# A change to a kernel

A Trainium2 kernel in raw Bass. Each change is traced through the code before it is run; then its result is given, and at the end why.

## The inputs

From the reference program:

~~~python
kernel_name = 'mk_conv_seq_d1_conv_nchw128_3d322e'
~~~

The reference program's inputs, by name, type and shape:

~~~text
x: float32 [32, 128, 56, 56]
L0_conv_w1: float32 [128, 128, 3, 3]
L0_conv_alpha1: float32 [1]
L0_conv_gamma1: float32 [128]
L0_conv_beta1: float32 [128]
L0_conv_w2: float32 [128, 128, 3, 3]
L0_conv_alpha2: float32 [1]
L0_conv_gamma2: float32 [128]
L0_conv_beta2: float32 [128]
~~~

## The kernel

This version passes the check below. Parts that the changes do not touch are left out, as marked.

~~~python
from contextlib import ExitStack
import concourse.bass as bass
import numpy as np
from concourse import mybir
F32 = mybir.dt.float32
F32R = mybir.dt.float32r
BF16 = mybir.dt.bfloat16
ALU = mybir.AluOpType
ACT = mybir.ActivationFunctionType
BN_EPS = 1e-5
Q_MIN, Q_MAX = -4.0, 3.0
ROUND = 12582912.0
SCALE = 24.0
SLOTS = 10
XBUFS = 7
ARENA_XBUFS = 6
KEPT = 4
HALVED = 2
def residual_block(nc, x, w1, alpha1, gamma1, beta1, w2, alpha2, gamma2, beta2, out):
    IMAGES, C, H, W = x.shape
    TAPS = w1.shape[2] * w1.shape[3]
    PIX = H * W
    GROUPS = 2
    G_TILES = 5
    TILES = GROUPS * G_TILES
    WINO = 4 * TILES
    N = TILES * W
    CHUNKS = [(40, 48), (48, 56)]
    NC = len(CHUNKS)
    PITCH = W + 1
    N_RUN = TILES * PITCH
    N_SIZE = (N_RUN + 7) // 8 * 8
    LEAD = 1
    M = 6
    PAIRS = M // 2
    QUAD = 4
    M_BANK = [2, 4, 6, 0, 4, 6]
    CHUNK_BANK = [2, 3]
    D_ROWS = H - WINO + 1
    D_PLANE = LEAD + D_ROWS * PITCH + 1
    P_PLANE = (LEAD + 2 * TILES * PITCH + 7) // 8 * 8
    D_SIZE = (D_PLANE + 7) // 8 * 8
    RELU_PARTS = [(WINO - 1, H), (0, WINO - 1)]
    NR = len(RELU_PARTS)
    SUMS = TAPS + 12
    WEIGHTS = TAPS + 15
    M_WEIGHT = [12, 15, 18, 21, 9, 6]
    NSQ = 3
    SUM_COLS = 4 + NC + 4
    COLS = SUM_COLS + NSQ
    SPILL = IMAGES - SLOTS
    STEPS = 2 * IMAGES
    AHEAD = 3
    PADS = 2 * (2 * PAIRS + 2) + 2
    LSQ_G = float(np.float32(1.0) / np.sqrt(np.float32(float(C * C * TAPS) * Q_MAX)))
    assert C == 128 and CHUNKS[0][0] == WINO and CHUNKS[-1][1] == H and SLOTS % 2 == 0 and SPILL % 2 == 0
    xi = x.rearrange("b c h w -> b c (h w)")
    oi = out.rearrange("b c h w -> b c (h w)")
    y1_dram = nc.dram_tensor("conv1_spill", (SPILL, C, PIX), F32, kind="Internal").ap()
    y2_dram = nc.dram_tensor("conv2_spill", (SPILL, C, PIX), F32, kind="Internal").ap()
    with ExitStack() as ctx:
        def sb(name, shape, dt):
            return ctx.enter_context(nc.sbuf_tensor(name, shape, dt))
        def sem(name):
            return ctx.enter_context(nc.semaphore(name))
        slots = sb("slots", [C, SLOTS, W + PIX], F32)
        AT_W, AT_D = 0, PIX
        AT_QP = AT_D + 2 * D_SIZE + 2 * N_SIZE
        AT_V = AT_QP + 6 * N
        AT_P = AT_V + M * N
        TEMPS = AT_P + 2 * PAIRS * P_PLANE
        XBUF_AT = [AT_W, AT_QP + 6 * N - PIX, AT_V, AT_D, AT_P, TEMPS - PIX]
# ... lines 73 to 77 left out
        def placed(name, n, dt, start):
            return nc.alloc_sbuf_tensor_at(name, [C, n], dt, offset=base + start * 4)
# ... lines 80 to 82 left out
        wT = [w1T, nc.alloc_sbuf_tensor_at("w2T", [C, WEIGHTS, C], F32R, offset=w2_base)]
# ... lines 84 to 89 left out
        m1, m3 = (placed(name, N_RUN, F32, AT_D + 2 * D_SIZE + k * N_SIZE) for k, name in enumerate(("m1", "m3")))
        d1, s1 = (placed(name, N_RUN, F32, TEMPS + k * N_SIZE) for k, name in enumerate(("d1", "s1")))
# ... lines 92 to 105 left out
        psum = ctx.enter_context(nc.psum_tensor("conv_psum", [C, 8, 512], F32))
# ... lines 107 to 136 left out
        m_done = sem("m_done")
        outer_done = sem("outer_done")
        outer_rows_ready = sem("outer_rows_ready")
        m_copied = sem("m_copied")
        sums_ready = sem("sums_ready")
        rows_ready = sem("rows_ready")
        chunk_done = sem("chunk_done")
        evac_done = sem("evac_done")
# ... lines 145 to 155 left out
        SR = 6
        RR = 4
        OR = 4
        OD = 2
        def slot(p, r0=0, r1=H):
            a, b = (r0 + 1) * W, (r1 + 1) * W
            if isinstance(p, int):
                return slots[:, p % SLOTS, a:b]
            return slots[:, bass.ds(p % SLOTS, 1), a:b].rearrange("c s n -> c (s n)")
        def every_fourth(p, r0):
            return slot(p, 0, WINO).rearrange("c (g r four w) -> c g r four w", g=GROUPS, four=4, w=W)[:, :, :, r0, :]
        def outer_two(p):
            rows = slot(p, 0, WINO).rearrange("c (r four w) -> c r four w", four=4, w=W)
            return rows[:, :, 0:4:3, :]
        def two_of_four(p, r0, first):
            rows = slot(p, r0, r0 + WINO).rearrange("c (r n) -> c r n", n=4 * W)
            return rows[:, :, first * W:(first + 2) * W]
        def dram_image(t, i):
            if isinstance(i, int):
                return t[i]
            return t[bass.ds(i, 1)].rearrange("b c n -> c (b n)")
        def rows_of(ap):
            return ap.rearrange("c (r w) -> c r w", w=W)
        def window(plane, r0, r1):
            at = LEAD + r0 * PITCH
            return plane[:, at:at + (r1 - r0) * PITCH].rearrange("c (r w) -> c r w", w=PITCH)[:, :, 0:W]
        def run_length(rows):
            return (rows * PITCH - 1 + 1) // 2 * 2
        def run(plane, r0, r1, shift):
            at = LEAD + r0 * PITCH + shift
            return plane[:, at:at + run_length(r1 - r0)]
        def bank_run(bank, rows):
            return psum[:, bank, 0:run_length(rows)]
        def bank_rows(bank, rows):
            at = bank * 512 - min(bank, 1)
            flat = psum.rearrange("c b n -> c (b n)")[:, at:at + rows * PITCH]
            col = min(bank, 1)
            return flat.rearrange("c (r w) -> c r w", w=PITCH)[:, :, col:col + W]
        def group_rows(bank):
            return psum[:, bank:bank + GROUPS, 0:G_TILES * PITCH].rearrange("c g (r w) -> c g r w", w=PITCH)[:, :, :, 0:W]
        G_RUN = run_length(G_TILES)
        def group_runs(bank):
            return psum[:, bank:bank + GROUPS, 0:G_RUN]
        def grouped(ap):
            return ap.rearrange("c (g n) -> c g n", g=GROUPS)[:, :, 0:G_RUN]
        def rows_in_group(ap, grp):
            return ap[:, grp * G_TILES * PITCH:(grp + 1) * G_TILES * PITCH].rearrange(
                "c (r w) -> c r w", w=PITCH)[:, :, 0:W]
        def pair_window(half, k):
            return window(v_plane[half][k], 0, 2 * TILES)
        def pair_rows(k):
            return rows_of(v_rows[:, 2 * k * N:2 * (k + 1) * N])
        W_LOTS = [[(0, 8), (8, 9), (9, 17), (17, SUMS)], [(0, 8), (8, 16), (16, SUMS)]]
        W_BANK = [[0, 1, 4, 5], [2, 3, 0]]
        EXPLICIT = 10
        TAKES = 6
        def w_bank(k, h):
            return psum[:, W_BANK[k][h], :].bitcast(BF16)
        def clip_taps(k):
            return nc.vector.tensor_scalar(w_raw[k], w_raw[k], tiny[:, 2 + k:3 + k], Q_MAX, ALU.mult, ALU.min)
        def round_taps(k):
            return nc.vector.tensor_scalar(w_raw[k], w_raw[k], Q_MIN, ROUND, ALU.max, ALU.add)
        def integer_taps(k):
            return nc.vector.tensor_scalar(w_int[k][:, 0:TAPS * C].rearrange("o (t c) -> o c t", t=TAPS),
                                           w_raw[k].rearrange("o (c t) -> o c t", t=TAPS),
                                           ROUND, None, ALU.subtract)
        SUM_OPS = 6
        def sum_taps(k, n):
            g0, g1, g2 = (w_int[k][:, kh * 3 * C:(kh + 1) * 3 * C] for kh in range(3))
            a, b, c, d = (w_int[k][:, (TAPS + 3 * j) * C:(TAPS + 3 * j + 3) * C] for j in range(4))
            out, in0, scalar, in1 = ((b, g2, 1.0, g0), (d, g2, 4.0, g0), (a, g1, 1.0, b), (b, g1, -1.0, b),
                                     (c, g1, 2.0, d), (d, g1, -2.0, d))[n]
            return nc.vector.scalar_tensor_tensor(out=out, in0=in0, scalar=scalar, in1=in1, op0=ALU.mult, op1=ALU.add)
        TURN = SLOTS - KEPT
        FINAL = ([(2 * SPILL + q, (2 * SPILL + q) % IMAGES, None) for q in range(TURN)]
                 + [(2 * SPILL + k % TURN, (SPILL + k) % IMAGES, k) for k in range(SPILL)]
                 + [(2 * SPILL + q, (2 * SPILL + q) % IMAGES, None) for q in range(TURN, SLOTS)])
        def parts_of(j):
            return [(0, H)] if j < IMAGES - HALVED else [(0, H // 2), (H // 2, H)]
        PARTS_BEFORE = [sum(len(parts_of(i)) for i in range(j)) for j in range(IMAGES + 1)]
        def stored(j):
            return out_stored[j % XBUFS], 16 * sum(len(parts_of(i)) for i in range(j % XBUFS, j + 1, XBUFS))
        block = ctx.enter_context(nc.Block())
        @block.sync
        def _(sp):
            def squared_through(g):
                sp.wait_ge(squared, g * NSQ + (NSQ + 1))
# ... lines 243 to 246 left out
            top = (WINO - 1) * W
            sp.dma_start(slot(0, WINO - 1, H), xi[0, :, top:PIX]).then_inc(x0_rest_landed, 16)
            sp.dma_start(slot(0, 0, WINO - 1), xi[0, :, 0:top]).then_inc(x0_top_landed, 16)
            sp.dma_start(slot(1), xi[1]).then_inc(x_landed[1], 16)
            sp.dma_start(w_raw[1], w2.rearrange("o c a b -> o (c a b)")).then_inc(w_landed[1], 16)
            sp.dma_start(slot(2), xi[2]).then_inc(x_landed[0], 16)
            def phase1_load(m, b, old=None, lot=None):
                sp.wait_ge(qp_ready, (m - 2) * 2 + 2)
                if isinstance(m, int) and m == SLOTS - 2:
                    sp.wait_ge(wT_ready, TAKES)
                if isinstance(m, int) and m == SLOTS - 1:
                    sp.wait_ge(w_int_ready[1], 1)
                if old is not None:
                    squared_through(old)
                    sp.wait_ge(y1_stored[b], lot * 16 + 16)
                sp.dma_start(slot(m), dram_image(xi, m)).then_inc(x_landed[b], 16)
            def phase1_store(k, b, lot):
                squared_through(k)
                if not (isinstance(lot, int) and lot == 0):
                    sp.wait_ge(y1_stored[b], lot * 16)
                sp.dma_start(dram_image(y1_dram, k), slot(k)).then_inc(y1_stored[b], 16)
            FIRST = SLOTS - AHEAD
            for k in range(FIRST):
# ... lines 270 to 281 left out
            def phase2_load(m, b, old, lot):
                sp.wait_ge(relu_ready, (m - 2) * NR + NR)
                squared_through(old + IMAGES)
                sp.wait_ge(y2_stored[b], lot * 16 + 16)
                sp.dma_start(slot(m + SPILL), dram_image(y1_dram, old)).then_inc(y1_landed[b], 16)
            def phase2_store(k, b, lot):
                squared_through(k + IMAGES)
                if not (isinstance(lot, int) and lot == 0):
                    sp.wait_ge(y2_stored[b], lot * 16)
                sp.dma_start(dram_image(y2_dram, k), slot(k + SPILL)).then_inc(y2_stored[b], 16)
            for k in range(FIRST):
                phase2_store(k, k % 2, k // 2)
# ... lines 294 to 301 left out
            def load_residual(j):
                sp.dma_start(xbuf[j % XBUFS], xi[FINAL[j][1]]).then_inc(res_landed[j % XBUFS], 16)
            def load_y2(j):
                sp.wait_ge(*stored(j - TURN))
                sp.dma_start(slot(FINAL[j][0]), y2_dram[FINAL[j][2]]).then_inc(y2_landed[j % XBUFS], 16)
            sp.wait_ge(m_done, IMAGES * QUAD + 1)
            load_residual(0)
            sp.wait_ge(v_ready, STEPS * PAIRS)
            load_residual(1)
            for k in range(PAIRS):
                sp.wait_ge(lo_ready[k], STEPS)
            load_residual(2)
            sp.wait_ge(chunk_done, STEPS * NC)
            sp.wait_ge(sums_ready, STEPS * SR - 2)
            load_residual(3)
            sp.wait_ge(m_done, STEPS * QUAD)
            load_residual(4)
            for b in range(2):
                sp.wait_ge(y2_stored[b], 16 * (SPILL // 2))
            sp.wait_ge(outer_done, STEPS * OD)
            load_residual(5)
            load_residual(6)
# ... lines 324 to 332 left out
        def _(pool):
# ... lines 334 to 345 left out
            def lo_of_pair(g, k):
                pool.wait_ge(hi_ready[k], g + 1)
                nc.gpsimd.tensor_tensor(pair_window(1, k), pair_rows(k), pair_window(0, k).bitcast(F32),
                                        ALU.subtract).then_inc(lo_ready[k], 1)
            pool.wait_ge(half_ready, 1)
            for k in range(2):
# ... lines 352 to 361 left out
        def _(act):
            for k, v in enumerate((gamma1, beta1, gamma2, beta2)):
                act.dma_start(gb[:, k:k + 1], v.rearrange("(c n) -> c n", n=1)).then_inc(small_landed, 16)
            def take(k, h, first, end, plane, scale):
                n = end - first
                nc.scalar.activation(wT[k][:, first:end, :],
                                     w_bank(k, h)[:, plane * C:(plane + n) * C].rearrange("c (t o) -> c t o", o=C),
                                     ACT.Copy, scale=scale).then_inc(wT_ready, 1)
            def take_w1():
                act.wait_ge(transposed, 1)
                take(0, 0, 0, 8, 0, SCALE)
                act.wait_ge(transposed, 2)
                take(0, 1, 8, 9, 0, SCALE)
                take(0, 0, 9, 12, 0, SCALE / 4)
                act.wait_ge(transposed, 3)
                take(0, 2, 12, 18, 0, -SCALE / 6)
                take(0, 2, 18, 20, 6, SCALE / 24)
                act.wait_ge(transposed, 4)
                take(0, 3, 20, 24, 0, SCALE / 24)
            def take_w2(h):
                act.wait_ge(transposed, len(W_LOTS[0]) + h + 1)
                if h == 0:
                    take(1, 0, 0, 8, 0, SCALE)
                    take(1, 0, 9, 12, 0, SCALE / 4)
                if h == 1:
                    take(1, 1, 8, 9, 0, SCALE)
                    take(1, 1, 12, 18, 1, -SCALE / 6)
                    take(1, 1, 18, 19, 7, SCALE / 24)
                if h == 2:
                    take(1, 2, 19, 24, 0, SCALE / 24)
            def hi_pair(g, k):
                act.wait_ge(v_ready, g * PAIRS + (k + 1))
                if not (isinstance(g, int) and g == 0):
                    if k < 2:
                        act.wait_ge(m_done, g * QUAD + (2 * k + 2 - QUAD))
                    else:
                        act.wait_ge(outer_done, g * OD)
                nc.scalar.copy(pair_window(0, k), pair_rows(k)).then_inc(hi_ready[k], 1)
            def hi_direct(g, p):
                if not (isinstance(g, int) and g == 0):
                    act.wait_ge(chunk_done, g * NC)
                nc.scalar.copy(window(d_plane[0], 0, D_ROWS),
                               rows_of(slot(p + SLOTS, WINO - 1))).then_inc(direct_hi_ready, 1)
            def take_m(g, j):
                if not (isinstance(g, int) and g == 0):
                    act.wait_ge(sums_ready, g * SR + (2 * j + 2 - SR))
                act.wait_ge(m_done, g * QUAD + (2 * j + 1))
                nc.scalar.copy(grouped((m1, m3)[j][:, :]), group_runs(M_BANK[2 * j])).then_inc(m_copied, 1)
            def take_chunk(g, p, b, j):
                r0, r1 = CHUNKS[j]
                col = 4 + j
                act.wait_ge(chunk_done, g * NC + (j + 1))
                nc.scalar.activation(rows_of(slot(p + SLOTS, r0, r1)), bank_rows(CHUNK_BANK[j], r1 - r0), ACT.Identity,
                                     accum_out=sums[b][:, col:col + 1]).then_inc(evac_done, 1)
            def square(g, p, b, phase, part, last=False):
                order = g * NSQ + (-1, 1, 2 if last else 3)[part]
                if part == 0 and isinstance(g, int) and g % IMAGES == 0:
                    order = g * NSQ
                if not (isinstance(order, int) and order == 0):
                    act.wait_ge(squared, order)
                if part == 0:
                    act.wait_ge(evac_done, g * NC + NC)
                    y, n = slot(p + 2 * SLOTS, WINO, H), (H - WINO) * W
                    into = squares[:, 0:n]
                elif part == 1:
                    act.wait_ge(rows_ready, g * RR + RR)
                    y, n = two_of_four(p + SLOTS, 0, 1), 2 * N
                    into = squares[:, 0:n].rearrange("c (r n) -> c r n", n=2 * W)
                else:
                    act.wait_ge(outer_rows_ready, g * OR + OR)
                    y, n = outer_two(p + SLOTS), 2 * N
                    into = squares[:, 0:n].rearrange("c (r two w) -> c r two w", two=2, w=W)
                col = SUM_COLS + part
                nc.scalar.activation(into, y, ACT.Square,
                                     bias=minus_shift[:, phase:phase + 1],
                                     accum_out=sums[b][:, col:col + 1]).then_inc(squared, 1)
            def relu(m, part):
                y = slot(m + SPILL, *RELU_PARTS[part])
                nc.scalar.activation(y, y, ACT.Relu, bias=affine[:, 0, 1:2],
                                     scale=affine[:, 0, 0:1]).then_inc(relu_ready, 1)
            def step(g, p, b, phase, first=False, last=False, input_ready=None, relu_next=None):
                take_m(g, 0)
                hi_pair(g, 2)
                if not last:
                    hi_pair(g + 1, 0)
                take_m(g, 1)
                if not first:
                    square(g - 1, p + (SLOTS - 1), 1 - b, phase, 2)
                if not last:
                    hi_pair(g + 1, 1)
                if relu_next is not None:
                    relu_next()
                if not last:
                    if not first:
                        act.wait_ge(totalled, g)
                    take_chunk(g + 1, p + 1, 1 - b, 0)
                square(g, p, b, phase, 1)
                if not last:
                    take_chunk(g + 1, p + 1, 1 - b, 1)
                    if input_ready is not None:
                        input_ready()
                        hi_direct(g + 2, p + 2)
                    square(g + 1, p + 1, 1 - b, phase, 0)
                if last:
                    square(g, p, b, phase, 2, last=True)
            def phase1(n, b, lot, **kind):
                def x_ready():
                    act.wait_ge(x_landed[b], lot * 16 + 16)
                step(n, n, b, 0, input_ready=x_ready, **kind)
# ... lines 471 to 474 left out
            hi_pair(0, 1)
            for j in range(NC):
                take_chunk(0, 0, 0, j)
            act.wait_ge(x_landed[1], 16)
            hi_direct(1, 1)
            act.wait_ge(shift_ready, 1)
            square(0, 0, 0, 0, 0)
            phase1(0, 0, 0, first=True)
            phase1(1, 1, 1)
            with act.Fori(1, (IMAGES - 2) // 2) as i:
# ... lines 485 to 488 left out
            for h in range(3):
                take_w2(h)
            def phase2(m, b, first=False, last=False, landed=None, more=True):
                def relu_next():
                    if landed is not None:
                        act.wait_ge(y1_landed[b], landed * 16)
                    for part in range(NR):
                        relu(m + 2, part)
                def relu_over():
                    act.wait_ge(relu_ready, m * NR + 3 * NR)
                step(m + IMAGES, m + SPILL, b, 1, first, last, relu_over if more else None,
                     relu_next if more else None)
# ... lines 501 to 526 left out
            for j, (p, image, _) in enumerate(FINAL):
                for n, (r0, r1) in enumerate(parts_of(j)):
# ... lines 529 to 533 left out
                    if j >= XBUFS and n == 0:
                        act.wait_ge(*stored(j - XBUFS))
                    act.dma_start(oi[image][:, r0 * W:r1 * W], z).then_inc(out_stored[j % XBUFS], 16)
        @block.vector
        def _(dve):
            steps = [0]
            def link(ins):
                steps[0] += 1
                ins.then_inc(dve_step, 1)
                dve.wait_ge(dve_step, steps[0])
# ... lines 544 to 552 left out
            link(nc.vector.tensor_tensor(alpha_squared[:, :], alpha[:, :], alpha[:, :], ALU.mult))
            def stt(out, in0, scalar, in1):
                return nc.vector.scalar_tensor_tensor(out=out, in0=in0, scalar=scalar, in1=in1,
                                                      op0=ALU.mult, op1=ALU.add)
            def at_least(semaphore, count):
                if not (isinstance(count, int) and count == 0):
                    dve.wait_ge(semaphore, count)
            def q_of(j, n=1):
                return q_rows[:, :].rearrange("c (i f) -> c i f", f=4 * W)[:, :, j * W:(j + n) * W]
            def p_of(j):
                return p_rows[:, :].rearrange("c (i f) -> c i f", f=2 * W)[:, :, j * W:(j + 1) * W]
            def make_front(g, p, between=None):
                v = [rows_of(v_rows[:, k * N:(k + 1) * N]) for k in range(M)]
                at_least(v_ready, g * PAIRS)
                stt(q_rows[:, :], slot(p, -1, WINO - 1), -4.0, slot(p, 1, WINO + 1)).then_inc(qp_ready, 1)
                dve.wait_ge(qp_ready, g * 2 + 1)
                at_least(lo_ready[0], g)
                nc.vector.tensor_tensor(v[0], q_of(2), q_of(1), ALU.add)
                nc.vector.tensor_tensor(v[1], q_of(2), q_of(1), ALU.subtract).then_inc(v_ready, 1)
                if between is not None:
                    between()
                nc.vector.tensor_tensor(p_rows[:, :].rearrange("c (i f) -> c i f", f=2 * W), two_of_four(p, 0, 2),
                                        two_of_four(p, 0, 0), ALU.subtract).then_inc(qp_ready, 1)
                dve.wait_ge(qp_ready, g * 2 + 2)
                at_least(lo_ready[1], g)
                stt(v[2], p_of(0), 2.0, p_of(1))
                stt(v[3], p_of(0), -2.0, p_of(1)).then_inc(v_ready, 1)
            def make_outer(g):
                at_least(lo_ready[2], g)
                both = v_rows[:, 4 * N:6 * N].rearrange("c (two r w) -> c r two w", two=2, w=W)
                q4 = q_rows[:, :].rearrange("c (i four w) -> c i four w", four=4, w=W)
                nc.vector.tensor_tensor(both, q4[:, :, 2:4, :], q4[:, :, 0:2, :], ALU.subtract).then_inc(v_ready, 1)
            def lo_direct(g, p):
                dve.wait_ge(direct_hi_ready, g + 1)
                nc.vector.tensor_tensor(window(d_plane[1], 0, D_ROWS), rows_of(slot(p, WINO - 1)),
                                        window(d_plane[0], 0, D_ROWS).bitcast(F32),
                                        ALU.subtract).then_inc(direct_lo_ready, 1)
            m2, m3_banks, m4 = (group_runs(M_BANK[k]) for k in (1, 2, 3))
            d, s = grouped(d1[:, :]), grouped(s1[:, :])
            def first_difference(g):
                at_least(outer_rows_ready, g * OR)
                dve.wait_ge(m_copied, g * 2 + 1)
                dve.wait_ge(m_done, g * QUAD + 2)
                nc.vector.tensor_tensor(d, grouped(m1[:, :]), m2, ALU.subtract).then_inc(sums_ready, 1)
                nc.vector.tensor_tensor(s, grouped(m1[:, :]), m2, ALU.add).then_inc(sums_ready, 1)
            def second_difference(g):
                dve.wait_ge(m_copied, g * 2 + 2)
                dve.wait_ge(m_done, g * QUAD + 4)
                nc.vector.tensor_tensor(m3_banks, grouped(m3[:, :]), m4, ALU.subtract).then_inc(sums_ready, 1)
                dve.wait_ge(sums_ready, g * SR + 3)
                nc.vector.tensor_tensor(m4, grouped(m3[:, :]), m4, ALU.add).then_inc(sums_ready, 1)
            def row(g, p, b, r, bank, scalar, in1, ready):
                for grp in range(GROUPS):
                    col = r + grp * (4 + NC)
                    in0 = psum[:, bank + grp, 0:G_TILES * PITCH].rearrange("c (r w) -> c r w", w=PITCH)[:, :, 0:W]
                    nc.vector.scalar_tensor_tensor(out=every_fourth(p, r)[:, grp, :, :], in0=in0, scalar=scalar,
                                                   in1=rows_in_group(in1, grp), op0=ALU.mult, op1=ALU.add,
                                                   accum_out=sums[b][:, col:col + 1]).then_inc(ready, 1)
            def inner_rows(g, p, b):
                row(g, p, b, 1, M_BANK[2], 2.0, d1, rows_ready)
                dve.wait_ge(sums_ready, g * SR + 4)
                row(g, p, b, 2, M_BANK[3], 4.0, s1, rows_ready)
                dve.wait_ge(rows_ready, g * RR + RR)
                stt(s, m4, 1.0, s).then_inc(sums_ready, 1)
                stt(d, m3_banks, 8.0, d).then_inc(sums_ready, 1)
            def outer_row(g, p, b, j):
                dve.wait_ge(outer_done, g * OD + (j + 1))
                dve.wait_ge(sums_ready, g * SR + (SR - 1 + j))
                row(g, p, b, (0, 3)[j], M_BANK[QUAD + j], 1.0, (s1, d1)[j], outer_rows_ready)
            def add_totals(g, b, phase, last=False):
                dve.wait_ge(squared, g * NSQ + (NSQ if last else NSQ + 1))
                at_least(totalled, g)
                nc.vector.tensor_tensor(totals[:, phase, :], totals[:, phase, :], sums[b][:, :],
                                        ALU.add).then_inc(totalled, 1)
            def find_shift(g, phase):
                dve.wait_ge(evac_done, g * NC + NC)
                link(nc.vector.reduce_sum(tiny[:, 13:14], sums[0][:, 4:4 + NC], mybir.AxisListType.X))
                nc.vector.tensor_scalar(minus_shift[:, phase:phase + 1], tiny[:, 13:14], -1.0 / ((H - WINO) * W), None,
                                        ALU.mult).then_inc(shift_ready, 1)
            def step(g, p, b, phase, first=False, last=False, input_ready=None):
                first_difference(g)
                second_difference(g)
                inner_rows(g, p, b)
                if not first and not last:
                    add_totals(g - 1, 1 - b, phase)
                if not last:
                    make_outer(g + 1)
                if input_ready is not None:
                    input_ready()
                    make_front(g + 2, p + 2, lambda: outer_row(g, p, b, 0))
                    lo_direct(g + 2, p + 2)
                else:
                    outer_row(g, p, b, 0)
                outer_row(g, p, b, 1)
                if last:
                    add_totals(g - 1, 1 - b, phase)
            def batchnorm_affine(phase):
# ... lines 650 to 655 left out
                link(nc.vector.reduce_sum(total, totals[:, phase, 0:SUM_COLS], mybir.AxisListType.X))
                link(nc.vector.tensor_scalar(off, total, 1.0 / n, minus_shift[:, phase:phase + 1], ALU.mult, ALU.add))
                link(nc.vector.tensor_scalar(t, off, off, None, ALU.mult))
                link(nc.vector.reduce_sum(squares_total, totals[:, phase, SUM_COLS:COLS], mybir.AxisListType.X))
                link(nc.vector.scalar_tensor_tensor(out=var, in0=squares_total, scalar=1.0 / n, in1=t,
                                                    op0=ALU.mult, op1=ALU.subtract))
                link(nc.vector.tensor_scalar(t, var, 0.0, alpha_squared[:, phase:phase + 1], ALU.max, ALU.mult))
                nc.vector.tensor_scalar(v, t, BN_EPS, None, ALU.add).then_inc(var_ready, 1)
                link(nc.vector.tensor_scalar(minus_mean, total, -1.0 / n, None, ALU.mult))
                dve.wait_ge(small_landed, 4 * 16)
# ... lines 666 to 671 left out
                nc.vector.tensor_scalar(affine[:, phase, 1:2], minus_mean, affine[:, phase, 0:1], be,
                                        ALU.mult, ALU.add).then_inc(affine_ready, 1)
            def phase1(n, b, lot, first=False):
                def x_ready():
                    dve.wait_ge(x_landed[b], lot * 16 + 16)
                step(n, n, b, 0, first, input_ready=x_ready)
# ... lines 678 to 714 left out
            batchnorm_affine(0)
            def phase2(m, b, first=False):
                def relu_over():
                    dve.wait_ge(relu_ready, m * NR + 3 * NR)
                step(m + IMAGES, m + SPILL, b, 1, first, input_ready=relu_over)
# ... lines 720 to 726 left out
            lo_direct(IMAGES + 1, SPILL + 1)
            phase2(0, 0, first=True)
            phase2(1, 1)
            with dve.Fori(1, (IMAGES - 2) // 2) as i:
                for b in range(2):
                    phase2(i * 2 + b, b)
            step(STEPS - 2, SPILL + IMAGES - 2, 0, 1)
            step(STEPS - 1, SPILL + IMAGES - 1, 1, 1, last=True)
            add_totals(STEPS - 1, 1, 1, last=True)
            batchnorm_affine(1)
            dve.wait_ge(affine_ready, 2)
            back = [0] * XBUFS
            for j, (p, _, spilled) in enumerate(FINAL):
                b = j % XBUFS
                dve.wait_ge(res_landed[b], 16 * (j // XBUFS + 1))
                if spilled is not None:
                    back[b] += 1
                    dve.wait_ge(y2_landed[b], 16 * back[b])
                for r0, r1 in parts_of(j):
                    z = slot(p, r0, r1)
                    nc.vector.scalar_tensor_tensor(out=z, in0=z, scalar=affine[:, 1, 0:1],
                                                   in1=xbuf[b][:, r0 * W:r1 * W],
                                                   op0=ALU.mult, op1=ALU.add).then_inc(added, 1)
        @block.tensor
        def _(pe):
            def transpose_lot(k, h):
                first, end = W_LOTS[k][h]
                for t in range(first, end):
                    last = nc.tensor.transpose(w_bank(k, h)[:, (t - first) * C:(t - first + 1) * C],
                                               w_int[k][:, t * C:(t + 1) * C], ident[:, :])
                last.then_inc(transposed, 1)
            def product(g, w, k):
                for grp in range(GROUPS):
                    for kw in range(3):
                        for half in range(2):
                            r0 = (k % 2) * TILES + grp * G_TILES
                            last = nc.tensor.matmul(bank_run(M_BANK[k] + grp, G_TILES),
                                                    w[:, M_WEIGHT[k] + kw, :],
                                                    run(v_plane[half][k // 2], r0, r0 + G_TILES, kw - 1),
                                                    start=(kw == 0 and half == 0),
                                                    stop=(kw == 2 and half == 1))
                return last
            def inner_products(g, w):
                first_step = isinstance(g, int) and g == 0
                for k in range(QUAD):
                    if k == 0:
                        pe.wait_ge(lo_ready[0], g + 1)
                        pe.wait_ge(evac_done, g * NC + NC)
                    if k == 2:
                        pe.wait_ge(lo_ready[1], g + 1)
                    if not first_step:
                        if k == 1:
                            pe.wait_ge(outer_rows_ready, g * OR - 2)
                        if k == 2:
                            pe.wait_ge(outer_rows_ready, g * OR)
                        if k == 3:
                            pe.wait_ge(sums_ready, g * SR)
                    product(g, w, k).then_inc(m_done, 1)
            def outer_products(g, w):
                pe.wait_ge(lo_ready[2], g + 1)
                for j in range(2):
                    pe.wait_ge(sums_ready, g * SR + (2, SR)[j])
                    product(g, w, QUAD + j).then_inc(outer_done, 1)
            taps = sorted(((kh, kw) for kh in range(3) for kw in range(3)), key=lambda t: t != (1, 1))
            def chunk(g, j, w):
                if j == 0:
                    pe.wait_ge(direct_lo_ready, g + 1)
                    if not (isinstance(g, int) and g % IMAGES == 0):
                        pe.wait_ge(m_copied, g * 2 - 1)
                for n, (kh, kw) in enumerate(taps):
                    r0 = CHUNKS[j][0] + kh - 1
                    r1 = min(H, CHUNKS[j][1] + kh - 1)
                    for half in range(2):
                        last = nc.tensor.matmul(bank_run(CHUNK_BANK[j], r1 - r0),
                                                w[:, kh * 3 + kw, :],
                                                run(d_plane[half], r0 - WINO + 1, r1 - WINO + 1, kw - 1),
                                                start=(n == 0 and half == 0), stop=(n == TAPS - 1 and half == 1))
                last.then_inc(chunk_done, 1)
            def chunks(g, w):
                for j in range(NC):
                    chunk(g, j, w)
            def convolve(g, w):
                inner_products(g, w)
                chunks(g + 1, w)
                outer_products(g, w)
            pe.wait_ge(ident_ready, 1)
            pe.wait_ge(w_int_ready[0], 1)
            transpose_lot(0, 0)
            transpose_lot(0, 1)
            pe.wait_ge(wT_ready, 2)
            pe.wait_ge(pads_ready, PADS)
            chunk(0, 0, wT[0])
            pe.wait_ge(w_int_ready[0], 2)
            transpose_lot(0, 2)
            transpose_lot(0, 3)
            chunk(0, 1, wT[0])
            pe.wait_ge(wT_ready, TAKES)
            convolve(0, wT[0])
            convolve(1, wT[0])
            with pe.Fori(1, IMAGES // 2 - 1) as i:
                for b in range(2):
                    convolve(i * 2 + b, wT[0])
            convolve(IMAGES - 2, wT[0])
            inner_products(IMAGES - 1, wT[0])
            outer_products(IMAGES - 1, wT[0])
            pe.wait_ge(w_int_ready[1], 2)
            pe.wait_ge(m_copied, IMAGES * 2 - 1)
            transpose_lot(1, 0)
            transpose_lot(1, 1)
            pe.wait_ge(sums_ready, IMAGES * SR)
            transpose_lot(1, 2)
            pe.wait_ge(wT_ready, 2 * TAKES)
            chunks(IMAGES, wT[1])
            with pe.Fori(IMAGES // 2, IMAGES - 1) as i:
                for b in range(2):
                    convolve(i * 2 + b, wT[1])
            convolve(STEPS - 2, wT[1])
            inner_products(STEPS - 1, wT[1])
            outer_products(STEPS - 1, wT[1])
_INS = ["x", "L0_conv_w1", "L0_conv_alpha1", "L0_conv_gamma1", "L0_conv_beta1",
        "L0_conv_w2", "L0_conv_alpha2", "L0_conv_gamma2", "L0_conv_beta2"]
def kernel(**inputs):
    import concourse.bacc as bacc
    from concourse.bass_utils import run_bass_kernel_spmd
    nc = bacc.Bacc("TRN2", target_bir_lowering=False, num_devices=1, dynamic_dma_scratch_size=1024)
    arrays, args = {}, []
    for name in _INS:
        a = np.ascontiguousarray(inputs[name])
        arrays[f"in_{name}"] = a
        args.append(nc.dram_tensor(f"in_{name}", a.shape, mybir.dt.from_np(a.dtype), kind="ExternalInput").ap())
    o = nc.dram_tensor("out", arrays["in_x"].shape, F32, kind="ExternalOutput").ap()
    residual_block(nc, *args, o)
    r = run_bass_kernel_spmd(nc, [arrays], core_ids=[0])
    return r.results[0]["out"]
~~~

## The check

Each version is built for the chip and then run in the instruction-level simulator with its race detector on. The run must end, and the outputs must be finite and agree with the reference within bounds. A version can fail by a data race, a semaphore race, a deadlock, NaN or inf, wrong values, a read of memory that it has not written, or a refusal by the build. The simulator fills memory that was never written with NaN and refuses most reads of bytes that still belong to an earlier tile.

## Change 1, to the kernel above

~~~diff
--- before.py
+++ after.py
@@ -34,8 +34,7 @@
     M = 6
     PAIRS = M // 2
     QUAD = 4
-    M_BANK = [2, 4, 6, 0, 4, 6]
-    CHUNK_BANK = [2, 3]
+    M_BANK = [[2, 4, 0, 6, 4, 2], [6, 4, 0, 2, 4, 6]]
     D_ROWS = H - WINO + 1
     D_PLANE = LEAD + D_ROWS * PITCH + 1
     P_PLANE = (LEAD + 2 * TILES * PITCH + 7) // 8 * 8
@@ -196,6 +195,8 @@
         G_RUN = run_length(G_TILES)
         def group_runs(bank):
             return psum[:, bank:bank + GROUPS, 0:G_RUN]
+        def chunk_bank(b, j):
+            return M_BANK[1 - b][0] + j
         def grouped(ap):
             return ap.rearrange("c (g n) -> c g n", g=GROUPS)[:, :, 0:G_RUN]
         def rows_in_group(ap, grp):
@@ -402,16 +403,16 @@
                     act.wait_ge(chunk_done, g * NC)
                 nc.scalar.copy(window(d_plane[0], 0, D_ROWS),
                                rows_of(slot(p + SLOTS, WINO - 1))).then_inc(direct_hi_ready, 1)
-            def take_m(g, j):
+            def take_m(g, b, j):
                 if not (isinstance(g, int) and g == 0):
                     act.wait_ge(sums_ready, g * SR + (2 * j + 2 - SR))
                 act.wait_ge(m_done, g * QUAD + (2 * j + 1))
-                nc.scalar.copy(grouped((m1, m3)[j][:, :]), group_runs(M_BANK[2 * j])).then_inc(m_copied, 1)
+                nc.scalar.copy(grouped((m1, m3)[j][:, :]), group_runs(M_BANK[b][2 * j])).then_inc(m_copied, 1)
             def take_chunk(g, p, b, j):
                 r0, r1 = CHUNKS[j]
                 col = 4 + j
                 act.wait_ge(chunk_done, g * NC + (j + 1))
-                nc.scalar.activation(rows_of(slot(p + SLOTS, r0, r1)), bank_rows(CHUNK_BANK[j], r1 - r0), ACT.Identity,
+                nc.scalar.activation(rows_of(slot(p + SLOTS, r0, r1)), bank_rows(chunk_bank(b, j), r1 - r0), ACT.Identity,
                                      accum_out=sums[b][:, col:col + 1]).then_inc(evac_done, 1)
             def square(g, p, b, phase, part, last=False):
                 order = g * NSQ + (-1, 1, 2 if last else 3)[part]
@@ -440,11 +441,11 @@
                 nc.scalar.activation(y, y, ACT.Relu, bias=affine[:, 0, 1:2],
                                      scale=affine[:, 0, 0:1]).then_inc(relu_ready, 1)
             def step(g, p, b, phase, first=False, last=False, input_ready=None, relu_next=None):
-                take_m(g, 0)
+                take_m(g, b, 0)
                 hi_pair(g, 2)
                 if not last:
                     hi_pair(g + 1, 0)
-                take_m(g, 1)
+                take_m(g, b, 1)
                 if not first:
                     square(g - 1, p + (SLOTS - 1), 1 - b, phase, 2)
                 if not last:
@@ -587,20 +588,20 @@
                 nc.vector.tensor_tensor(window(d_plane[1], 0, D_ROWS), rows_of(slot(p, WINO - 1)),
                                         window(d_plane[0], 0, D_ROWS).bitcast(F32),
                                         ALU.subtract).then_inc(direct_lo_ready, 1)
-            m2, m3_banks, m4 = (group_runs(M_BANK[k]) for k in (1, 2, 3))
+            m2, m3_banks, m4 = ([group_runs(M_BANK[b][k]) for b in range(2)] for k in (1, 2, 3))
             d, s = grouped(d1[:, :]), grouped(s1[:, :])
-            def first_difference(g):
+            def first_difference(g, b):
                 at_least(outer_rows_ready, g * OR)
                 dve.wait_ge(m_copied, g * 2 + 1)
                 dve.wait_ge(m_done, g * QUAD + 2)
-                nc.vector.tensor_tensor(d, grouped(m1[:, :]), m2, ALU.subtract).then_inc(sums_ready, 1)
-                nc.vector.tensor_tensor(s, grouped(m1[:, :]), m2, ALU.add).then_inc(sums_ready, 1)
-            def second_difference(g):
+                nc.vector.tensor_tensor(d, grouped(m1[:, :]), m2[b], ALU.subtract).then_inc(sums_ready, 1)
+                nc.vector.tensor_tensor(s, grouped(m1[:, :]), m2[b], ALU.add).then_inc(sums_ready, 1)
+            def second_difference(g, b):
                 dve.wait_ge(m_copied, g * 2 + 2)
                 dve.wait_ge(m_done, g * QUAD + 4)
-                nc.vector.tensor_tensor(m3_banks, grouped(m3[:, :]), m4, ALU.subtract).then_inc(sums_ready, 1)
+                nc.vector.tensor_tensor(m3_banks[b], grouped(m3[:, :]), m4[b], ALU.subtract).then_inc(sums_ready, 1)
                 dve.wait_ge(sums_ready, g * SR + 3)
-                nc.vector.tensor_tensor(m4, grouped(m3[:, :]), m4, ALU.add).then_inc(sums_ready, 1)
+                nc.vector.tensor_tensor(m4[b], grouped(m3[:, :]), m4[b], ALU.add).then_inc(sums_ready, 1)
             def row(g, p, b, r, bank, scalar, in1, ready):
                 for grp in range(GROUPS):
                     col = r + grp * (4 + NC)
@@ -609,16 +610,16 @@
                                                    in1=rows_in_group(in1, grp), op0=ALU.mult, op1=ALU.add,
                                                    accum_out=sums[b][:, col:col + 1]).then_inc(ready, 1)
             def inner_rows(g, p, b):
-                row(g, p, b, 1, M_BANK[2], 2.0, d1, rows_ready)
+                row(g, p, b, 1, M_BANK[b][2], 2.0, d1, rows_ready)
                 dve.wait_ge(sums_ready, g * SR + 4)
-                row(g, p, b, 2, M_BANK[3], 4.0, s1, rows_ready)
+                row(g, p, b, 2, M_BANK[b][3], 4.0, s1, rows_ready)
                 dve.wait_ge(rows_ready, g * RR + RR)
-                stt(s, m4, 1.0, s).then_inc(sums_ready, 1)
-                stt(d, m3_banks, 8.0, d).then_inc(sums_ready, 1)
+                stt(s, m4[b], 1.0, s).then_inc(sums_ready, 1)
+                stt(d, m3_banks[b], 8.0, d).then_inc(sums_ready, 1)
             def outer_row(g, p, b, j):
                 dve.wait_ge(outer_done, g * OD + (j + 1))
                 dve.wait_ge(sums_ready, g * SR + (SR - 1 + j))
-                row(g, p, b, (0, 3)[j], M_BANK[QUAD + j], 1.0, (s1, d1)[j], outer_rows_ready)
+                row(g, p, b, (0, 3)[j], M_BANK[b][QUAD + j], 1.0, (s1, d1)[j], outer_rows_ready)
             def add_totals(g, b, phase, last=False):
                 dve.wait_ge(squared, g * NSQ + (NSQ if last else NSQ + 1))
                 at_least(totalled, g)
@@ -630,8 +631,8 @@
                 nc.vector.tensor_scalar(minus_shift[:, phase:phase + 1], tiny[:, 13:14], -1.0 / ((H - WINO) * W), None,
                                         ALU.mult).then_inc(shift_ready, 1)
             def step(g, p, b, phase, first=False, last=False, input_ready=None):
-                first_difference(g)
-                second_difference(g)
+                first_difference(g, b)
+                second_difference(g, b)
                 inner_rows(g, p, b)
                 if not first and not last:
                     add_totals(g - 1, 1 - b, phase)
@@ -755,40 +756,43 @@
                     last = nc.tensor.transpose(w_bank(k, h)[:, (t - first) * C:(t - first + 1) * C],
                                                w_int[k][:, t * C:(t + 1) * C], ident[:, :])
                 last.then_inc(transposed, 1)
-            def product(g, w, k):
+            def product(g, b, w, k):
                 for grp in range(GROUPS):
                     for kw in range(3):
                         for half in range(2):
                             r0 = (k % 2) * TILES + grp * G_TILES
-                            last = nc.tensor.matmul(bank_run(M_BANK[k] + grp, G_TILES),
+                            last = nc.tensor.matmul(bank_run(M_BANK[b][k] + grp, G_TILES),
                                                     w[:, M_WEIGHT[k] + kw, :],
                                                     run(v_plane[half][k // 2], r0, r0 + G_TILES, kw - 1),
                                                     start=(kw == 0 and half == 0),
                                                     stop=(kw == 2 and half == 1))
                 return last
-            def inner_products(g, w):
+            def inner_products(g, b, w):
                 first_step = isinstance(g, int) and g == 0
                 for k in range(QUAD):
                     if k == 0:
                         pe.wait_ge(lo_ready[0], g + 1)
-                        pe.wait_ge(evac_done, g * NC + NC)
                     if k == 2:
                         pe.wait_ge(lo_ready[1], g + 1)
                     if not first_step:
+                        if k == 0:
+                            pe.wait_ge(sums_ready, g * SR)
                         if k == 1:
                             pe.wait_ge(outer_rows_ready, g * OR - 2)
-                        if k == 2:
+                        if k == 3:
                             pe.wait_ge(outer_rows_ready, g * OR)
-                        if k == 3:
-                            pe.wait_ge(sums_ready, g * SR)
-                    product(g, w, k).then_inc(m_done, 1)
-            def outer_products(g, w):
+                    product(g, b, w, k).then_inc(m_done, 1)
+            def outer_products(g, b, w, last=False):
                 pe.wait_ge(lo_ready[2], g + 1)
-                for j in range(2):
-                    pe.wait_ge(sums_ready, g * SR + (2, SR)[j])
-                    product(g, w, QUAD + j).then_inc(outer_done, 1)
+                pe.wait_ge(sums_ready, g * SR + 2)
+                product(g, b, w, QUAD).then_inc(outer_done, 1)
+                if last:
+                    pe.wait_ge(m_copied, g * 2 + 1)
+                else:
+                    pe.wait_ge(evac_done, g * NC + 2 * NC)
+                product(g, b, w, QUAD + 1).then_inc(outer_done, 1)
             taps = sorted(((kh, kw) for kh in range(3) for kw in range(3)), key=lambda t: t != (1, 1))
-            def chunk(g, j, w):
+            def chunk(g, b, j, w):
                 if j == 0:
                     pe.wait_ge(direct_lo_ready, g + 1)
                     if not (isinstance(g, int) and g % IMAGES == 0):
@@ -797,52 +801,50 @@
                     r0 = CHUNKS[j][0] + kh - 1
                     r1 = min(H, CHUNKS[j][1] + kh - 1)
                     for half in range(2):
-                        last = nc.tensor.matmul(bank_run(CHUNK_BANK[j], r1 - r0),
+                        last = nc.tensor.matmul(bank_run(chunk_bank(b, j), r1 - r0),
                                                 w[:, kh * 3 + kw, :],
                                                 run(d_plane[half], r0 - WINO + 1, r1 - WINO + 1, kw - 1),
                                                 start=(n == 0 and half == 0), stop=(n == TAPS - 1 and half == 1))
                 last.then_inc(chunk_done, 1)
-            def chunks(g, w):
+            def chunks(g, b, w):
                 for j in range(NC):
-                    chunk(g, j, w)
-            def convolve(g, w):
-                inner_products(g, w)
-                chunks(g + 1, w)
-                outer_products(g, w)
+                    chunk(g, b, j, w)
+            def convolve(g, b, w):
+                inner_products(g, b, w)
+                chunks(g + 1, 1 - b, w)
+                outer_products(g, b, w)
             pe.wait_ge(ident_ready, 1)
             pe.wait_ge(w_int_ready[0], 1)
             transpose_lot(0, 0)
             transpose_lot(0, 1)
             pe.wait_ge(wT_ready, 2)
             pe.wait_ge(pads_ready, PADS)
-            chunk(0, 0, wT[0])
+            chunk(0, 0, 0, wT[0])
             pe.wait_ge(w_int_ready[0], 2)
             transpose_lot(0, 2)
             transpose_lot(0, 3)
-            chunk(0, 1, wT[0])
+            chunk(0, 0, 1, wT[0])
             pe.wait_ge(wT_ready, TAKES)
-            convolve(0, wT[0])
-            convolve(1, wT[0])
+            convolve(0, 0, wT[0])
+            convolve(1, 1, wT[0])
             with pe.Fori(1, IMAGES // 2 - 1) as i:
                 for b in range(2):
-                    convolve(i * 2 + b, wT[0])
-            convolve(IMAGES - 2, wT[0])
-            inner_products(IMAGES - 1, wT[0])
-            outer_products(IMAGES - 1, wT[0])
+                    convolve(i * 2 + b, b, wT[0])
+            convolve(IMAGES - 2, 0, wT[0])
+            inner_products(IMAGES - 1, 1, wT[0])
+            outer_products(IMAGES - 1, 1, wT[0], last=True)
             pe.wait_ge(w_int_ready[1], 2)
-            pe.wait_ge(m_copied, IMAGES * 2 - 1)
-            transpose_lot(1, 0)
-            transpose_lot(1, 1)
             pe.wait_ge(sums_ready, IMAGES * SR)
-            transpose_lot(1, 2)
+            for h in range(3):
+                transpose_lot(1, h)
             pe.wait_ge(wT_ready, 2 * TAKES)
-            chunks(IMAGES, wT[1])
+            chunks(IMAGES, 0, wT[1])
             with pe.Fori(IMAGES // 2, IMAGES - 1) as i:
                 for b in range(2):
-                    convolve(i * 2 + b, wT[1])
-            convolve(STEPS - 2, wT[1])
-            inner_products(STEPS - 1, wT[1])
-            outer_products(STEPS - 1, wT[1])
+                    convolve(i * 2 + b, b, wT[1])
+            convolve(STEPS - 2, 0, wT[1])
+            inner_products(STEPS - 1, 1, wT[1])
+            outer_products(STEPS - 1, 1, wT[1], last=True)
 _INS = ["x", "L0_conv_w1", "L0_conv_alpha1", "L0_conv_gamma1", "L0_conv_beta1",
         "L0_conv_w2", "L0_conv_alpha2", "L0_conv_gamma2", "L0_conv_beta2"]
 def kernel(**inputs):
~~~

### Trace

1. The hunks, in order.
 - `M_BANK` becomes two rows indexed by step parity b. `CHUNK_BANK` goes, and `chunk_bank(b, j)` is `M_BANK[1 - b][0] + j`.
 - ACT: `take_m` gains b, and `take_chunk` reads `chunk_bank(b, j)`.
 - DVE: `m2`, `m3_banks`, `m4`, `row` and the differences index by b.
 - PE: `product` and `chunk` index by b.
 - `inner_products` loses `pe.wait_ge(evac_done, g * NC + NC)`. Its `sums_ready, g * SR` wait moves from k=3 to k=0, and `outer_rows_ready, g * OR` moves from k=2 to k=3.
 - `outer_products` drops `sums_ready` SR before its second product and waits on `evac_done, g * NC + 2 * NC`, or on `m_copied, g * 2 + 1` when last.
 - The turn between phases drops the `m_copied` wait; all three transpose lots follow `sums_ready, IMAGES * SR`.

2. Bank table.
 - b=0: m1 in 2,3; m2 in 4,5; m3 in 0,1; m4 in 6,7; outer 0 in 4,5; outer 3 in 2,3. Its own chunks are in 6,7.
 - b=1: m1 in 6,7; m2 in 4,5; m3 in 0,1; m4 in 2,3; outer 0 in 4,5; outer 3 in 6,7. Its own chunks are in 2,3.
 Every base plus group or chunk index stays at 7 or below. `bank_rows` for bank 7 starts at 3583, spans 456 elements and slices from column 1, so the first element read is 3584, the start of bank 7. The shapes are unchanged.

3. Do the parities agree between engines? PE runs `chunks(g + 1, 1 - b, w)` and ACT runs `take_chunk(g + 1, p + 1, 1 - b, 0)`. For step 0, PE runs `chunk(0, 0, 0, wT[0])` and ACT `take_chunk(0, 0, 0, j)`: both use 6,7. STEPS-2 uses 0 and STEPS-1 uses 1 on the printed engines. The first chunks of phase 2 on PE are `chunks(IMAGES, 0, wT[1])`; the ACT counterpart is left out. The printed calls agree.

4. A middle step, g=3 (b=1), bank by bank.
 - k=0 writes 6,7. The last users are m4 of step 2, read by `stt(s, m4[b], 1.0, s)` as the fifth sum of step 2. The wait `sums_ready` >= 18 covers it.
 - k=1 writes 4,5. The last user is outer row 0 of step 2, covered by `outer_rows_ready` >= 10.
 - k=2 writes 0,1. The last user is m3_banks of step 2, the sixth sum, covered by 18.
 - k=3 writes 2,3. The last user is outer row 3 of step 2, covered by `outer_rows_ready` >= 12. Before that, banks 2,3 held chunk(3), and `outer_products(2)` waited for `evac_done` >= 8, which is four chunk pairs, steps 0 to 3.
 - chunk(4) (b=0) writes 6,7 after `m_copied` >= 7, the copy of m1 of step 3.
 - k=4 writes 4,5 after `sums_ready` >= 20, both reads of m2.
 - k=5 writes 6,7 after `evac_done` >= 10, when chunk(4) is out.
 The steady state closes, and the evacuation of chunk(g) is guarded by the outer product of step g-1.

5. Can the earlier `evac_done` wait make a cycle? Step 1: PE stops before k=5 until evac_done reaches 6. ACT reaches `take_chunk(2, ..., 0)` after take_m, hi_pair(2,1), square(0,2) and `totalled` >= 1. DVE gives that in `add_totals(0)`, which needs squared >= 4. The count is square(0,0)=1, (0,1)=2, (1,0)=3, (0,2)=4, all before the chunk. `take_chunk(2, ..., 1)` follows square(1,1), which needs rows_ready of step 1, resting on m_done 8. None of these needs k=5 of step 1. No cycle shows in phase 1. In phase 2 `relu_next` also precedes; its load waits are partly left out, and the printed ones name older images.

6. The last step of a phase passes `last=True`: outer 3 goes into 6,7 (b=1), which held m1, and `m_copied` >= 2g+1 is that copy. No chunk for g+1 has been issued yet. This closes.

7. Transposes. `W_BANK[0]` is 0,1,4,5 and chunk(0) uses 6,7, so they no longer meet. The takes are finished by `wT_ready, TAKES` before step 0 products. `W_BANK[1]` is 2,3,0; in step IMAGES-1 those hold m4 and m3, and `sums_ready, IMAGES * SR` includes both final reads. chunk(IMAGES) writes 6,7 after outer row 3 of IMAGES-1: `direct_lo_ready` >= IMAGES+1 comes from a DVE subtraction of phase 2, whose input passed through relu and the phase 1 statistics, hence after the outer rows. That path is partly in left out code, but plausible.

8. The first trip, g=0. Who guards chunk(0)? The guard for chunk(g) now sits in `outer_products(g-1)`, and there is no step -1. PE program: chunk(0,0) into bank 6, chunk(0,1) into bank 7, `wT_ready` >= 6, then `inner_products(0, 0, w)`.
 - k=0: waits `lo_ready[0]` >= 1, writes 2,3.
 - k=1: no wait, writes 4,5.
 - k=2: waits `lo_ready[1]` >= 1, writes 0,1.
 - k=3: `if not first_step` skips everything; `product(0, 0, w, 3)` writes 6,7 with `start=True`.
 The question is whether ACT's reads of 6,7 by `take_chunk(0, 0, 0, j)` are ordered before it.

9. Test for an indirect order. ACT issues `hi_pair(0, 1)` and then the two `take_chunk` calls. The only semaphores PE waits on after chunk(0,1) are `wT_ready` 6, `lo_ready[0]` 1 and `lo_ready[1]` 1. The takes that give `wT_ready` wait only on `transposed`; their call is in left out lines, but the counts do not come from the evacuation. `lo_ready[1]` comes from Pool after `pool.wait_ge(hi_ready[k], g + 1)`, that is `hi_ready[1]` >= 1, which `hi_pair(0, 1)` increments before the evacuations are issued. Increments made after the evacuation are evac_done, direct_hi_ready 2, squared and m_copied. PE reads none of them before k=3 of step 0. Pool lines are partly left out, but the printed wait of the pair is satisfied by the earlier ACT copy. In the version before, `pe.wait_ge(evac_done, 2)` at k=0 gave this order.

10. So the matmuls of k=3 in step 0 and the ACT Identity reads of banks 6 and 7 touch the same bytes on two engines, with no semaphore between them. The Trainium skill's PSUM page says that a TensorE write and a ScalarE read of one bank and quadrant are not arbitrated, so software must guard by bank. Three products separate them in time, but elapsed time is not an order.

11. The same gap at g=IMAGES (b=0). `chunks(IMAGES, 0, wT[1])` writes 6,7, then the Fori starts. k=0 waits on `sums_ready` IMAGES*6 and k=3 on `outer_rows_ready` IMAGES*4, both from phase 1. No evac wait is printed before k=3. ACT's order there is left out, so only the missing direct wait is certain.

12. Weighing. The steady state, last steps and transpose banks close. The removed wait leaves chunk(0)'s evacuation unordered against m4 of step 0 in banks 6,7, and this meets the check early in the run. The values may well come out right on the simulated schedule, because k=3 is late. A deadlock is not indicated. The forecast is that the race detector reports a PSUM data race between PE and ACT.

Verdict before the run: it fails with a data race (chance of passing: 9 in 100).

### Result

The version failed with a data race.

~~~text
PsumBankConflict: PSUM bank conflict (core 0): PE WRITE(conv_psum) and the earlier Activation READ(conv_psum) both use PSUM bank 6, partitions 0-31, and nothing orders them: the earlier instruction is Activation instruction #14 and engine PE is only synchronized with Activation instructions through #13.
Prior Instruction I-692 : ACT Activation wait:S[chunk_done]>=1 out=[dt.float32@slots_set+2296:[[31920, 128], [1, 448]], dt.float32@sums0_set+4:[[13, 128], [1, 1]]] in=[dt.float32@conv_psum_set+3072:[[4096, 128], [57, 8], [1, 56]], 0, 1, 0] func=ActivationFunctionType.Identity  update:S[evac_done]++1
Current Instruction I-3810 :  PE Matmult out=[dt.float32@conv_psum_set+3072:[[4096, 128], [1, 284]]] in=[dt.float32r@v1_hi_55_set+570:[[1144, 128], [1, 284]], dt.float32r@w1T_49_set+2688:[[3072, 128], [1, 128]]] start_tensor_calc=True stop_tensor_calc=False tile_size=(128, 128) tile_position=(0, 0) 
~~~

## Trying a fix

Steps 8 and 9 found this. Instruction #14 is `take_chunk(0, 0, 0, 0)` reading bank 6; the matmul with weight offset 2688 = 21 * 128 and plane offset 570 is k=3, grp 0, kw 0. Step 11 names the same missing wait at g=IMAGES; a k=3 wait on `evac_done` serves both.

~~~diff
--- before.py
+++ after.py
@@ -775,4 +775,6 @@
                     if k == 2:
                         pe.wait_ge(lo_ready[1], g + 1)
+                    if k == 3:
+                        pe.wait_ge(evac_done, g * NC + NC)
                     if not first_step:
                         if k == 0:
~~~

At g=0 the wait for 2 orders both evacuations before m4 overwrites banks 6 and 7, and at g=IMAGES it does the same. Elsewhere the preceding outer product already waited for that count. The old kernel needed the same count earlier, at k=0, so no new cycle should come from this wait. The remaining risk is a second fault around the phase turn or the phase 2 loads, whose lines are partly left out. Chance of passing: 88 in 100.

The patched version passed the check.

The pass confirms that the added wait admits no deadlock or reported race in the simulator; the patched version was not run on a chip. The patch cures the fault at g=0. At other steps except g=IMAGES the count was already awaited in `outer_products`, so it adds no order there. It gives up only the freedom of k=3 to start before the evacuation. That g=IMAGES needed the wait was not tested alone.

## Why change 1 failed

The rule comes from the message and from the Trainium skill's PSUM page: a TensorE write and a ScalarE read of one bank and quadrant must be ordered by software. Before the change, `pe.wait_ge(evac_done, g * NC + NC)` at k=0 gave that order.

On a chip the hazard is real: nothing arbitrates, and a late evacuation could collide or read overwritten sums. Three products lie between, so a given run may escape (not run).

The trace in hindsight. The forecast was right. Steps 8 and 9 decided it: chunk 0 in banks 6,7, `if not first_step` skipping every wait at k=3, and no ACT increment after the evacuation reaching PE.

Step 7 is false in one word: it says that `W_BANK[0]` and chunk(0) "no longer meet", but the earlier `CHUNK_BANK` was 2,3 and `W_BANK[0]` is 0,1,4,5, so they did not meet before either. Step 9's list of ACT increments after the evacuation is incomplete: `hi_pair(0, 2)` and the later pairs also increment `hi_ready` after it. Its conclusion holds, because PE waits on no count that depends on these before k=3 of step 0.

Step 7 rested in part on left-out lines for chunk(IMAGES), step 9 on the left-out call of `take_w1` and left-out Pool lines, and step 5 on left-out load waits. The patched version settles step 5's doubt about a cycle for the simulator. Step 11's second place, g=IMAGES, was not reported by the failing run, which stopped at step 0. Whether a race was possible there rests on ACT's left-out order; the printed lines show only that no direct wait stood there. The patched version waits there for `evac_done` >= IMAGES * 2 + 2.

To carry over. When a wait on a bank's reader moves from the step that reuses the bank to the step before it, check the first trip and each restart of the pipeline, where the step before may not exist or may not run the moved wait.
